# Overlapping the last attention chunk's output projection with the first chunk of the second feed-forward pass

A Trainium2 kernel in raw Bass, reviewed for correctness before it was run.

## The reference

~~~python
import numpy as np
import jax
import jax.numpy as jnp
def _softmax(x, axis=-1):
    return jax.nn.softmax(x, axis=axis)
def _gelu(x):
    return jax.nn.gelu(x, approximate=True)
def _silu(x):
    return jax.nn.silu(x)
def _sigmoid(x):
    return jax.nn.sigmoid(x)
def _layernorm(x, axis=-1, eps=1e-05):
    m = jnp.mean(x, axis=axis, keepdims=True)
    v = jnp.var(x, axis=axis, keepdims=True)
    return (x - m) / jnp.sqrt(v + eps)
def _scatter_add(tgt, idx, src, axis=0):
    return tgt.at[idx].add(src)
def _segment_sum(src, seg, n):
    return jax.ops.segment_sum(src, seg, n)
kernel_name = 'mk_macaron_d1_jaxref_r8_4b6b0a'
def setup_inputs(seed: int=0):
    np.random.seed(seed)
    _w = jnp.asarray
    def _L0_attn_setup():
        import jax, jax.numpy as jnp
        import numpy as np
        import math
        D_MODEL = 256
        NUM_HEAD = 16
        HEAD_DIM = D_MODEL // NUM_HEAD
        def _trunc_normal(key, shape, std):
            return jax.random.truncated_normal(key, -3.0, 3.0, shape, dtype=jnp.float32) * std
        key = jax.random.key(seed)
        kx, kp, ko = jax.random.split(key, 3)
        b, s = (4, 256)
        x = jax.random.normal(kx, (b, s, D_MODEL), dtype=jnp.float32)
        sigma_p = math.sqrt(2.0 / (D_MODEL + 3 * D_MODEL))
        w_project = _trunc_normal(kp, (3 * D_MODEL, D_MODEL), sigma_p)
        sigma_o = math.sqrt(2.0 / (D_MODEL + D_MODEL))
        w_out = _trunc_normal(ko, (D_MODEL, D_MODEL), sigma_o)
        return {'x': x, 'w_project': w_project, 'w_out': w_out}
    _L0_attn_in = _L0_attn_setup()
    def _L0_ffn_setup():
        import jax, jax.numpy as jnp
        import numpy as np
        BLOCK_SIZE = 32
        HIDDEN_SIZE = 256
        MLP_DIM = 2048
        NVFP4_LUT = jnp.array([0.0, 0.5, 1.0, 1.5, 2.0, 3.0, 4.0, 6.0, 0.0, -0.5, -1.0, -1.5, -2.0, -3.0, -4.0, -6.0], dtype=jnp.float32)
        def dequant_nvfp4(W_packed, scales, block=BLOCK_SIZE):
            N = W_packed.shape[0]
            low = W_packed & 15
            high = W_packed >> 4 & 15
            idx = jnp.stack([low, high], axis=-1).reshape(N, -1)
            vals = NVFP4_LUT[idx]
            K = vals.shape[1]
            vals = vals.reshape(N, K // block, block) * scales[:, :, None]
            return vals.reshape(N, K)
        key = jax.random.key(seed)
        ks = jax.random.split(key, 7)
        x = jax.random.normal(ks[0], (4, 32, HIDDEN_SIZE), dtype=jnp.float32)
        gate_W_packed = jax.random.randint(ks[1], (MLP_DIM, HIDDEN_SIZE // 2), 0, 32, dtype=jnp.int32)
        gate_scales = jax.random.uniform(ks[2], (MLP_DIM, HIDDEN_SIZE // BLOCK_SIZE), dtype=jnp.float32) * 0.1 + 0.001
        up_W_packed = jax.random.randint(ks[3], (MLP_DIM, HIDDEN_SIZE // 2), 0, 32, dtype=jnp.int32)
        up_scales = jax.random.uniform(ks[4], (MLP_DIM, HIDDEN_SIZE // BLOCK_SIZE), dtype=jnp.float32) * 0.1 + 0.001
        down_W_packed = jax.random.randint(ks[5], (HIDDEN_SIZE, MLP_DIM // 2), 0, 32, dtype=jnp.int32)
        down_scales = jax.random.uniform(ks[6], (HIDDEN_SIZE, MLP_DIM // BLOCK_SIZE), dtype=jnp.float32) * 0.1 + 0.001
        return {'x': x, 'gate_W_packed': gate_W_packed, 'gate_scales': gate_scales, 'up_W_packed': up_W_packed, 'up_scales': up_scales, 'down_W_packed': down_W_packed, 'down_scales': down_scales}
    _L0_ffn_in = _L0_ffn_setup()
    _d = {'L0_attn_x': _L0_attn_in['x'], 'L0_attn_w_project': _L0_attn_in['w_project'], 'L0_attn_w_out': _L0_attn_in['w_out'], 'L0_ffn_gate_W_packed': _L0_ffn_in['gate_W_packed'], 'L0_ffn_gate_scales': _L0_ffn_in['gate_scales'], 'L0_ffn_up_W_packed': _L0_ffn_in['up_W_packed'], 'L0_ffn_up_scales': _L0_ffn_in['up_scales'], 'L0_ffn_down_W_packed': _L0_ffn_in['down_W_packed'], 'L0_ffn_down_scales': _L0_ffn_in['down_scales']}
    _x0 = _d['L0_attn_x']
    _d['L0_attn_x'] = jax.random.normal(jax.random.fold_in(jax.random.key(seed), 1), (1, 2048, 256), dtype=_x0.dtype)
    del _x0
    return _d
def reference(L0_attn_x, L0_attn_w_project, L0_attn_w_out, L0_ffn_gate_W_packed, L0_ffn_gate_scales, L0_ffn_up_W_packed, L0_ffn_up_scales, L0_ffn_down_W_packed, L0_ffn_down_scales):
    def _L0_attn_ref(x, w_project, w_out):
        import jax, jax.numpy as jnp
        import numpy as np
        import math
        D_MODEL = 256
        NUM_HEAD = 16
        HEAD_DIM = D_MODEL // NUM_HEAD
        def _trunc_normal(key, shape, std):
            return jax.random.truncated_normal(key, -3.0, 3.0, shape, dtype=jnp.float32) * std
        b, s, d = x.shape
        qkv = jnp.einsum('bsd,od->bso', x, w_project)
        qkv = qkv.reshape(b, s, 3, NUM_HEAD, HEAD_DIM)
        qkv = jnp.transpose(qkv, (2, 0, 3, 1, 4))
        q, k, v = (qkv[0], qkv[1], qkv[2])
        att = jnp.einsum('bhqd,bhkd->bhqk', q, k) / math.sqrt(HEAD_DIM)
        causal = jnp.triu(jnp.ones((s, s), dtype=bool), k=1)
        att = jnp.where(causal[None, None, :, :], jnp.float32(-1000000000.0), att)
        att = jax.nn.softmax(att, axis=-1)
        out = jnp.einsum('bhqk,bhkd->bhqd', att, v)
        out = jnp.transpose(out, (0, 2, 1, 3)).reshape(b, s, d)
        return jnp.einsum('bsd,od->bso', out, w_out)
    def _L0_ffn_ref(x, gate_W_packed, gate_scales, up_W_packed, up_scales, down_W_packed, down_scales):
        import jax, jax.numpy as jnp
        import numpy as np
        BLOCK_SIZE = 32
        HIDDEN_SIZE = 256
        MLP_DIM = 2048
        NVFP4_LUT = jnp.array([0.0, 0.5, 1.0, 1.5, 2.0, 3.0, 4.0, 6.0, 0.0, -0.5, -1.0, -1.5, -2.0, -3.0, -4.0, -6.0], dtype=jnp.float32)
        def dequant_nvfp4(W_packed, scales, block=BLOCK_SIZE):
            N = W_packed.shape[0]
            low = W_packed & 15
            high = W_packed >> 4 & 15
            idx = jnp.stack([low, high], axis=-1).reshape(N, -1)
            vals = NVFP4_LUT[idx]
            K = vals.shape[1]
            vals = vals.reshape(N, K // block, block) * scales[:, :, None]
            return vals.reshape(N, K)
        B, S, H = x.shape
        xt = x.reshape(B * S, H)
        Wg = dequant_nvfp4(gate_W_packed, gate_scales)
        Wu = dequant_nvfp4(up_W_packed, up_scales)
        Wd = dequant_nvfp4(down_W_packed, down_scales)
        gate = jnp.einsum('th,nh->tn', xt, Wg)
        up = jnp.einsum('th,nh->tn', xt, Wu)
        gelu = jnp.tanh(0.7978845608028654 * (gate + 0.044715 * gate ** 3)) * gate * 0.5 + gate * 0.5
        inter = gelu * up
        out = jnp.einsum('tn,hn->th', inter, Wd)
        return out.reshape(B, S, H)
    x = L0_attn_x
    x = x + 0.5 * _L0_ffn_ref(_layernorm(x, axis=-1), L0_ffn_gate_W_packed, L0_ffn_gate_scales, L0_ffn_up_W_packed, L0_ffn_up_scales, L0_ffn_down_W_packed, L0_ffn_down_scales)
    x = x + _L0_attn_ref(_layernorm(x, axis=-1), L0_attn_w_project, L0_attn_w_out)
    x = x + 0.5 * _L0_ffn_ref(_layernorm(x, axis=-1), L0_ffn_gate_W_packed, L0_ffn_gate_scales, L0_ffn_up_W_packed, L0_ffn_up_scales, L0_ffn_down_W_packed, L0_ffn_down_scales)
    return x
_drawn_inputs = setup_inputs
def setup_inputs(seed=0):
    import zlib
    import numpy as np
    out = dict(_drawn_inputs(seed))
    spreads = {}
    factors = {'L0_attn_w_project': 4.753, 'L0_attn_w_out': 4.92}
    for name, (base, spread) in spreads.items():
        noise = np.random.default_rng([zlib.crc32(name.encode()), seed]).standard_normal(out[name].shape)
        drawn = base * np.exp(spread * noise) if base else spread * noise
        out[name] = jnp.asarray(drawn.astype(out[name].dtype))
    for name, factor in factors.items():
        out[name] = (out[name] * factor).astype(out[name].dtype)
    return out
~~~

## The kernel before

This version passed the check below.

Parts that the change does not touch are left out, as marked.

~~~python
import concourse.bass as bass
from concourse import mybir
from contextlib import ExitStack
def macaron_block(nc, x, w_project, w_out, gate_packed, gate_scales, up_packed, up_scales,
                  down_packed, down_scales, out):
    f32, f16, i32 = mybir.dt.float32, mybir.dt.float16, mybir.dt.int32
    ALU, ACT, AX = mybir.AluOpType, mybir.ActivationFunctionType, mybir.AxisListType
    P = 128
    T, D = x.shape[1], x.shape[2]
    F = gate_packed.shape[0]
    BLK = D // gate_scales.shape[1]
    HEADS, HD = 16, D // 16
    TT = T // P
    CT = 512
    NCH = T // CT
    TPC = CT // P
    NT = F // P
    KT = D // P
    NJ = NT // 2
    EPS = 1e-5
    GH = 4
    NG = HEADS // GH
    NPAIR = HEADS // 2
    BIG = 30000.0
    MSCALE = 256.0
    MSCALE_PAIR = 0x5C005C00
    EXP_SCALE = float(HD) ** -0.5
    X_POW, W_POW, P_POW, V_POW = 11, 12, 14, 6
    I_POW = -8
    FP4_POW = 14
    ctx = ExitStack()
    with ctx:
        def sb(name, shape, dt):
            return ctx.enter_context(nc.sbuf_tensor(name, shape, dt))
        def sem(name):
            return ctx.enter_context(nc.semaphore(name))
# ... lines 37 to 94 left out
        qk_dram = nc.dram_tensor("qk_split", [2, 4, P, T], f16, kind="Internal").ap()
        ps = ctx.enter_context(nc.psum_tensor("ps", [P, 8 * 512], f32))
# ... lines 97 to 128 left out
        NPIECE = 4
# ... lines 130 to 132 left out
        W_BANKS = 2
        FIRST_PIECES = 2
# ... lines 135 to 139 left out
        POWER_TILE, PROJ_TILE = 3, 6
        DECODE_AHEAD = 4
        LEAD = 1700
# ... lines 143 to 146 left out
        NGRP = NG * NCH
# ... lines 148 to 204 left out
        LN_STEP = first_step[NG + 1] + 1
# ... lines 206 to 210 left out
        def _(sp):
# ... lines 212 to 234 left out
            def load_queries(c):
                if c >= 2:
                    sp.wait_ge(s_score, GH * first_step[NG * (c - 1)])
                for half in range(2):
                    for row in range(3):
# ... lines 240 to 260 left out
            for n in range(NGRP):
                c, g = n // NG, n % NG
                sp.wait_ge(s_slot_read, place['rows', n])
                for a in range(2):
                    r = 64 * a + 3 * HD
# ... lines 266 to 277 left out
            sp.wait_ge(s_store, 16 * NCH)
        def normalise(pool, own, job, chunk):
            pool.wait_ge(s_stats, job + 1)
            own(pool.tensor_scalar(neg_mean[:, :], mv[:, :, 0], -1.0, None, ALU.mult))
            own(pool.tensor_scalar(rstd[:, :], mv[:, :, 1], EPS, 2.0 ** (-2 * X_POW), ALU.add, ALU.mult))
            own(pool.tensor_tensor(rstd[:, :], rstd[:, :], minus_half[:, :], ALU.pow))
            if job:
                pool.wait_ge(s_xt, job)
            for n in range(TPC):
                last = pool.tensor_scalar(yn[:, n, :], xres[:, D * (TPC * chunk + n):D * (TPC * chunk + n + 1)],
# ... lines 288 to 290 left out
        def _(pool):
            step = [0]
            def own(ins):
                ins.then_inc(s_pool, 1)
                step[0] += 1
                pool.wait_ge(s_pool, step[0])
            own(pool.memset(ident[:, :], 0.0))
            pool.affine_select(out=ident[:, :], in_=ident[:, :], compare_op=ALU.not_equal, fill=1.0,
                               base=0, pattern=[[-1, P]], channel_multiplier=1).then_inc(s_const, 1)
            own(pool.memset(minus_half[:, :], -0.5))
            own(pool.memset(ident16[:, :], 0.0))
# ... lines 302 to 349 left out
            pool.affine_select(out=tri_a[:, :], in_=tri_a[:, :], compare_op=ALU.is_gt, fill=0.0,
                               base=0, pattern=[[-1, P]], channel_multiplier=1)
            last = pool.affine_select(out=tri_b[:, :], in_=tri_b[:, :], compare_op=ALU.is_gt, fill=0.0,
                                      base=0, pattern=[[1, P]], channel_multiplier=-1)
            last.then_inc(s_const, 1)
            pool.wait_ge(s_const, 2)
            pool.wait_ge(s_wt, len(groups))
            pool.memset(v1[:, :, :, :], 1.0)
            pool.memset(kflat, MSCALE_PAIR).then_inc(s_ones, 1)
            pool.wait_ge(s_ones, 1)
            for job in range(2, 3 * NCH):
                normalise(pool, own, job, job % NCH)
                if job == NCH + 1:
                    pool.wait_ge(s_down_done, 1 + TPC * NCH)
                    pool.memset(qflat.bitcast(i32), 0).then_inc(s_qzero, 1)
# ... lines 365 to 367 left out
        def group_banks(k):
            kind, j = groups[k]
            src = w_bank(k).rearrange("p (k n) -> p k n", k=KT)
            if kind in ("gate", "up", "proj"):
                w = {"gate": wg, "up": wu, "proj": wp}[kind]
                return src, [w[:, s, :, 256 * j:256 * j + 256] for s in range(2)]
            w, a = (wd, 2 * j) if kind == "down" else (wo, 0)
            return src, [w[:, a:a + 2, D * s:D * s + D] for s in range(2)]
        def down_bank(n):
            return bank(4 + n % 2)
        XT_BANKS = ps[:, 6 * 512:8 * 512].rearrange("p (k t) -> p k t", k=KT)
        def copy_o(act, n, t):
            c, g = n // NG, n % NG
            if c and g == 0:
                act.wait_ge(s_slot, place["o", TPC * c - 1])
            act.wait_ge(s_pv, t)
            act.activation(oT[:, g, :], bank(3), ACT.Copy).then_inc(s_o, 1)
        @block.scalar
        def _(act):
            for k in range(NCH):
                if k == 1:
                    act.wait_ge(s_packed[1], 16)
                act.dma_start(xres[:, TPC * D * k:TPC * D * (k + 1)].rearrange("p (n d) -> p n d", d=D),
                              x[0, CT * k:CT * (k + 1), :].rearrange("(n p) d -> p n d", p=P)).then_inc(s_x[k], 16)
            act.sem_inc(s_gelu, 1)
            def weights_high(k):
                src, (high, _) = group_banks(k)
                act.wait_ge(s_wt, k + 1)
                act.activation(high, src, ACT.Copy).then_inc(s_wh, 1)
            def x_high(job, buf=0):
                act.wait_ge(s_xt, job + 1)
                act.activation(xT[:, buf, 0, :, :], XT_BANKS, ACT.Copy).then_inc(s_xh, 1)
            def ffn_chunk(cc, job, first=False):
                for n in range(NT):
                    act.wait_ge(s_gate, cc * NT + (n + 1))
                    act.wait_ge(s_prod, cc * NT + (1 if n < 3 else n - 1))
                    act.activation(gelu_ring[:, n % 3, :], bank(n % 2), ACT.Gelu_apprx_tanh,
                                   scale=gelu_in[:, 0:1]).then_inc(s_gelu, 1)
                    for k in behind[n] if first else ():
                        weights_high(k)
                if job is not None:
                    x_high(job)
            for k in range(2 * FIRST_PIECES):
                weights_high(k)
                if k == 3:
                    x_high(0)
            ffn_chunk(0, 1, first=True)
            with act.Fori(1, NCH - 1) as c:
                ffn_chunk(c, c + 1)
            ffn_chunk(NCH - 1, NCH)
            for c in range(NCH):
                if c >= 2:
                    act.wait_ge(s_qk_out, 16 * (c - 1))
                for m in range(4):
                    act.wait_ge(s_qk_ps, 4 * c + m + 1)
                    act.activation(qk_flat[:, c % 2, 0, m, :], bank(m % 2), ACT.Copy,
                                   scale=s_qk[:, 0:1]).then_inc(s_qkh, 1)
                if c < NCH - 1:
                    x_high(NCH + c + 1, (c + 1) % 2)
                for n in range(TPC):
                    act.wait_ge(s_v_ps, TPC * c + n + 1)
                    act.activation(v1[:, TPC * c + n, :, 0:HD],
                                   bank(2 + n % 2, D).rearrange("p (h e) -> p h e", e=HD), ACT.Copy,
                                   scale=2.0 ** (V_POW - X_POW - P_POW)).then_inc(s_v, 1)
            act.wait_ge(s_qk_out, 16 * NCH)
            for t, (n, c, g, j) in enumerate(steps):
                if n and t == first_step[n]:
                    read_o = (n - 1, t)
                else:
                    read_o = None
                q0 = max(0, P * (j - TPC * c))
                for h in range(GH):
                    b = GH * t + h
                    act.wait_ge(s_score, b + 1)
                    if b >= 8:
                        act.wait_ge(s_pv, (b - 8) // GH + 1)
                    act.activation(wreg[:, b % 8, 0:CT - q0], bank(b % 3, CT - q0), ACT.Exp,
                                   scale=EXP_SCALE).then_inc(s_p, 1)
                if read_o is not None:
                    copy_o(act, *read_o)
            copy_o(act, NGRP - 1, len(steps))
            with act.Fori(0, NCH - 1) as c:
                ffn_chunk(c + NCH, c + (2 * NCH + 1))
            ffn_chunk(2 * NCH - 1, None)
        @block.vector
        def _(dve):
            step = [0]
            def own(ins):
                ins.then_inc(s_dve, 1)
                step[0] += 1
                dve.wait_ge(s_dve, step[0])
            dve.sem_inc(s_prod, 1)
            dve.sem_inc(s_resid, 1)
            dve.wait_ge(s_scales, 48)
            for k, s in enumerate((sg, su, sd)):
                last = dve.tensor_reduce(amax[:, k:k + 1], s[:, :, :].rearrange("p a b -> p (a b)"), AX.X,
                                         ALU.max, apply_absolute_value=True)
            last.then_inc(s_amax, 1)
            def statistics(chunk, n):
                dve.bn_stats(stats[:, n, :], xres[:, bass.ds(chunk * (TPC * D) + n * D, D)]).then_inc(s_dve, 1)
            def aggregate():
                for n in range(TPC):
                    last = dve.bn_aggr(mv[:, n, :], stats[:, n, :])
# ... lines 471 to 475 left out
            def decode(n):
# ... lines 477 to 480 left out
                if m < 2:
                    w = nat[:, 512 * q:512 * q + 512]
                else:
                    w = nat.rearrange("p (k c) -> p k c", k=KT)[:, :, 256 * q:256 * q + 256]
                def like(t):
                    return t if m < 2 else t.rearrange("p (k c) -> p k c", k=KT)
                if n >= 2:
                    dve.wait_ge(s_vals, n - 1)
                for k in range(2):
                    dve.tensor_scalar(like(code_pair[n % 2][k]), w, 28 - 4 * k, 3, ALU.logical_shift_left,
                                      ALU.arith_shift_right).then_inc(s_dve, 1)
                for k in range(2):
                    step[0] += 1
                    dve.wait_ge(s_dve, step[0])
                    c = code_pair[n % 2][k]
                    last = dve.tensor_scalar(c, c, -0x72000000, None, ALU.bitwise_and)
# ... lines 497 to 510 left out
            for n in range(TPC):
                statistics(0, n)
            step[0] += TPC
            dve.wait_ge(s_dve, step[0])
            aggregate()
            decode(1)
            dve.tensor_scalar(kappa[:, :], pow_i[:, 0:1], 2.0 ** (I_POW - X_POW - W_POW), None, ALU.mult)
            dve.tensor_scalar(gelu_in[:, :], pow_r[:, 0:1], 2.0 ** (-X_POW - W_POW), None, ALU.mult)
            own(dve.tensor_scalar(tmp1[:, :], pow_r[:, 0:1], pow_r[:, 1:2], 0.5 * 2.0 ** (-I_POW - W_POW),
                                  ALU.mult, ALU.mult))
            own(dve.tensor_scalar(s_down[:, :], tmp1[:, :], pow_r[:, 2:3], None, ALU.mult))
            def projections_powers():
                dve.wait_ge(s_amax_all, 2)
                powers(slice(3, 5), P_POW)
                dve.tensor_scalar(s_qk[:, :], pow_r[:, 3:4], 2.0 ** (-X_POW - P_POW), None, ALU.mult)
                dve.tensor_scalar(s_out[:, :], pow_r[:, 3:4], pow_r[:, 4:5], 2.0 ** (-V_POW - P_POW),
                                  ALU.mult, ALU.mult).then_inc(s_scaled, 1)
            def x_low(job, buf=0):
                dve.wait_ge(s_xh, job + 1)
                dve.tensor_tensor(xT[:, buf, 1, :, :], XT_BANKS, xT[:, buf, 0, :, :], ALU.subtract).then_inc(s_xl, 1)
            FFN_STEPS = TPC
            def ffn_chunk(cc, c, job, chunk, base, first=False):
                def low(n):
                    if first:
                        return
                    dve.wait_ge(s_ihigh, cc * NT + (n + 1))
                    dve.tensor_tensor(inter[:, 1, n, :], prod_ring[:, n % 3, :], inter[:, 0, n, :],
                                      ALU.subtract).then_inc(s_inter, 1)
                dve.wait_ge(s_down_done, cc * TPC + 1)
                for n in range(NT):
                    if n >= 3:
                        dve.wait_ge(s_inter, cc * NT + (n - 2))
                    dve.wait_ge(s_up, cc * NT + (n + 1))
                    dve.wait_ge(s_gelu, cc * NT + (n + 2))
                    dve.scalar_tensor_tensor(out=prod_ring[:, n % 3, :], in0=bank(2 + n % 2),
                                             scalar=kappa[:, 0:1], in1=gelu_ring[:, n % 3, :],
                                             op0=ALU.mult, op1=ALU.mult).then_inc(s_prod, 1)
                    if job is not None and n == 4 + TPC:
                        dve.wait_ge(s_dve, step[0] if first else base + TPC)
                    if n:
                        low(n - 1)
                    dve.wait_ge(s_prod, cc * NT + (n + 2))
                    dve.tensor_copy(inter[:, 0, n, :], prod_ring[:, n % 3, :]).then_inc(s_ihigh, 1)
                    if job is not None and 4 <= n < 4 + TPC:
                        if n == 4:
                            dve.wait_ge(s_yn, job)
                        statistics(chunk, n - 4)
                        if first:
                            step[0] += 1
                    if job is not None and n == 4 + TPC:
                        aggregate()
                    if first:
                        if behind[n] and behind[n][0] // 2 + DECODE_AHEAD < 3 * NPIECE:
                            decode(behind[n][0] // 2 + DECODE_AHEAD)
                        if n == POWER_TILE:
                            projections_powers()
                        for k in behind[n]:
                            weights_low(k)
                low(NT - 1)
                if job is not None:
                    x_low(job)
                for n in range(TPC):
                    dve.wait_ge(s_down_done, cc * TPC + (n + 2))
                    dst = xres[:, bass.ds(c * (TPC * D) + n * D, D)]
                    dve.scalar_tensor_tensor(out=half_sum[:, n % 2, :], in0=down_bank(n)[:, D:2 * D],
                                             scalar=s_down[:, 0:1], in1=dst, op0=ALU.mult,
                                             op1=ALU.add).then_inc(s_half, 1)
                    dve.wait_ge(s_half, cc * TPC + (n + 1))
                    dve.scalar_tensor_tensor(out=dst, in0=down_bank(n)[:, 0:D], scalar=s_down[:, 0:1],
                                             in1=half_sum[:, n % 2, :], op0=ALU.mult,
                                             op1=ALU.add).then_inc(s_resid, 1)
            decode(2)
            weights_low(0)
            weights_low(1)
            decode(3)
            weights_low(2)
            weights_low(3)
            x_low(0)
            decode(4)
            dve.wait_ge(s_proj_in, 16)
            dve.tensor_reduce(amax[:, 3:4], proj_nat, AX.X, ALU.max, apply_absolute_value=True)
            dve.wait_ge(s_out_in, 16)
            dve.tensor_reduce(amax[:, 4:5], out_nat, AX.X, ALU.max,
                              apply_absolute_value=True).then_inc(s_amax, 1)
            decode(5)
            for k in range(1, NCH):
                dve.wait_ge(s_x[k], 16)
            ffn_chunk(0, 0, 1, 1, None, first=True)
            with dve.Fori(1, NCH - 1) as c:
                ffn_chunk(c, c, c + 1, c + 1, (c - 1) * FFN_STEPS + step[0])
            step[0] += FFN_STEPS * (NCH - 2)
            ffn_chunk(NCH - 1, NCH - 1, NCH, 0, step[0])
            step[0] += FFN_STEPS
            slot, read = [0], [0]
            def maxima(kind, n, unit):
                c, r = n // NG, n % 2
                at = 4 + 2 * (slot[0] % 2)
                if kind == "statistics":
                    dve.wait_ge(s_slot_read, place["project", TPC - 1])
                    for k in range(TPC):
                        statistics(0, k)
                    step[0] += TPC
                    dve.wait_ge(s_dve, step[0])
                    aggregate()
                    return
                if kind == "negate":
                    dve.wait_ge(s_slot_read, read[0])
                    m = m_part[:, r, 0, :]
                    if c >= 2:
# ... lines 620 to 627 left out
                if kind == "o":
                    o = bank(at).rearrange("p (h e) -> p h e", e=32)
                    own(dve.reciprocal(recip[:, r, :], o[:, :, HD]))
                    dve.tensor_tensor(att[:, r, :].rearrange("p (h e) -> p h e", e=HD), o[:, :, 0:HD],
                                      recip[:, r, :].unsqueeze(2).to_broadcast([P, HEADS, HD]), ALU.mult)\
                       .then_inc(s_slot_read, 1)
                elif kind == "split":
                    src = bank(at, D).rearrange("p (k t) -> p k t", k=KT)
                    own(dve.tensor_copy(attT[:, r, 0, :, :], src))
                    dve.tensor_tensor(attT[:, r, 1, :, :], src, attT[:, r, 0, :, :], ALU.subtract)\
                       .then_inc(s_slot_read, 1)
                elif kind == "project":
                    dst = xres[:, D * n:D * n + D]
                    own(dve.scalar_tensor_tensor(out=half_sum[:, r, :], in0=bank(at, D, D), scalar=s_out[:, 0:1],
                                                 in1=dst, op0=ALU.mult, op1=ALU.add))
                    dve.scalar_tensor_tensor(out=dst, in0=bank(at, D), scalar=s_out[:, 0:1],
                                             in1=half_sum[:, r, :], op0=ALU.mult,
                                             op1=ALU.add).then_inc(s_slot_read, 1)
                elif kind == "transpose":
                    src = ps[:, 512 * at:512 * at + 1024].rearrange("p (k t) -> p k t", k=KT)
# ... lines 648 to 650 left out
                    dve.tensor_tensor(xT[:, 0, 1, :, :], src, xT[:, 0, 0, :, :], ALU.subtract)\
                       .then_inc(s_slot_read, 1)
                    dve.wait_ge(s_slot_read, place[kind, n])
                    dve.sem_inc(s_xl, 1)
                elif kind == "rows":
                    if n >= 2:
                        dve.wait_ge(s_mdma[r], 16 * 2 * (n // 2))
                    dve.tensor_copy(m_rows[:, r, :], ps[0:32, 512 * at:512 * at + P // 2].bitcast(f16))\
                       .then_inc(s_slot_read, 1)
                else:
                    segs, width, (part, q, h, cnt) = unit
                    if cnt == 2:
                        src = ps[:, 512 * at:512 * at + 1024].rearrange("p (a n) -> p a n", a=2)[:, :, 0:width]
                    else:
                        src = ps[:, 512 * at:512 * at + width].rearrange("p (a n) -> p a n", a=1)
                    col = 8 * (h % 2) + TPC * (h // 2) + q
                    dve.tensor_reduce(m_part[:, r, part, col:col + 8 * (cnt - 1) + 1:8], src, AX.X, ALU.max)\
                       .then_inc(s_slot_read, 1)
                    read[0] = slot[0] + 1
                slot[0] += 1
            for c in range(NCH):
                if c < NCH - 1:
                    dve.wait_ge(s_yn, NCH + c + 1)
                    for n in range(TPC):
                        statistics(c + 1, n)
                    step[0] += TPC
                    dve.wait_ge(s_dve, step[0])
                    aggregate()
                for m in range(4):
                    dve.wait_ge(s_qkh, 4 * c + m + 1)
                    dve.scalar_tensor_tensor(out=qk_flat[:, c % 2, 1, m, :], in0=bank(m % 2), scalar=s_qk[:, 0:1],
                                             in1=qk_flat[:, c % 2, 0, m, :], op0=ALU.mult,
                                             op1=ALU.subtract).then_inc(s_qkl, 1)
                    if c == NCH - 1:
                        for u in early[m]:
                            maxima(*u)
                if c < NCH - 1:
                    x_low(NCH + c + 1, (c + 1) % 2)
            for k in range(4, 4 + TPC):
                for u in early[k]:
                    maxima(*u)
            dve.wait_ge(s_v, TT)
            dve.memset(bank(3), 0.0).then_inc(s_o, 1)
            for t in range(len(steps) + 1):
                for u in plan[t]:
                    maxima(*u)
            dve.wait_ge(s_slot_read, len(in_slots))
            with dve.Fori(0, NCH - 1) as c:
                ffn_chunk(c + NCH, c, c + (2 * NCH + 1), c + 1, c * FFN_STEPS + step[0])
            ffn_chunk(2 * NCH - 1, NCH - 1, None, None, None)
        @block.tensor
        def _(pe):
            pe.sem_inc(s_down_done, 1)
            pe.wait_ge(s_const, 1)
            def transpose_weights(k):
                kind, j = groups[k]
                dst = w_bank(k)
                if kind in ("gate", "up", "down"):
                    n = k // 2
                    pe.wait_ge(s_vals, n + 1)
                else:
                    pe.wait_ge(s_scaled, 3)
                if k >= W_BANKS:
                    pe.wait_ge(s_wl, k - W_BANKS + 1)
                for a in range(2):
                    for kt in range(KT):
                        if kind in ("gate", "up"):
                            v = vals[n % 4].rearrange("p (r k j) -> p r k j", r=4, k=2)
                            src, at = v[:, 2 * (j % 2) + a, kt, :], D * kt + P * a
                        elif kind == "down":
                            v = vals[n % 4].rearrange("p (r k j) -> p r k j", r=2, k=2)
                            src, at = v[:, a, kt, P * (j % 2):P * (j % 2) + P], D * kt + P * a
                        elif kind == "proj":
                            v = proj_nat.rearrange("p (m j k) -> p m j k", m=6, k=2)
                            src, at = v[:, 2 * j + a, :, kt], D * kt + P * a
                        else:
                            v = out_nat.rearrange("p (m k j) -> p m k j", m=2, k=2)
                            src, at = v[:, a, kt, :], D * kt + P * a
                        last = pe.transpose(dst[:, at:at + P], src, ident[:, :])
                last.then_inc(s_wt, 1)
            def transpose_x(job):
                pe.wait_ge(s_yn, job + 1)
                for n in range(TPC):
                    v = yn[:, n, :].rearrange("p (j k) -> p j k", k=KT)
                    for kt in range(KT):
                        last = pe.transpose(XT_BANKS[:, kt, P * n:P * n + P], v[:, :, kt], ident[:, :])
                last.then_inc(s_xt, 1)
            def three_passes(dst, w, cols, buf=0):
                for kt in range(KT):
                    pe.matmul(dst, w[:, 0, kt, cols], xT[:, buf, 0, kt, :], start=(kt == 0), stop=False)
                    pe.matmul(dst, w[:, 0, kt, cols], xT[:, buf, 1, kt, :], start=False, stop=False)
                    last = pe.matmul(dst, w[:, 1, kt, cols], xT[:, buf, 0, kt, :], start=False, stop=(kt == KT - 1))
                return last
            def ffn_chunk(cc, job_here, job, first=False):
                pe.wait_ge(s_xl, job_here + 1)
                for n in range(NT):
                    cols = slice(P * n, P * n + P)
                    if first:
                        pe.wait_ge(s_wl, groups.index(("up", n // 2)) + 1)
                    pe.wait_ge(s_gelu, cc * NT + (1 if n < 2 else n))
                    three_passes(bank(n % 2), wg, cols).then_inc(s_gate, 1)
                    pe.wait_ge(s_prod, cc * NT + (1 if n < 2 else n))
                    three_passes(bank(2 + n % 2), wu, cols).then_inc(s_up, 1)
                    for k in behind[n] if first else ():
                        transpose_weights(k)
                if job is not None:
                    transpose_x(job)
                if first:
                    pe.wait_ge(s_wl, len(groups))
                for m in range(TPC):
                    pe.wait_ge(s_resid, cc * TPC + (1 if m < 2 else m))
                    tok = slice(P * m, P * m + P)
                    for n in range(NT):
                        if m == 0:
                            pe.wait_ge(s_inter, cc * NT + (n + 1))
                        pe.matmul(down_bank(m), inter[:, 0, n, tok], wd[:, n, :], start=(n == 0), stop=False)
                        last = pe.matmul(down_bank(m)[:, 0:D], inter[:, 1, n, tok], wd[:, n, 0:D],
                                         start=False, stop=(n == NT - 1))
                    last.then_inc(s_down_done, 1)
            for k in range(2 * FIRST_PIECES):
                transpose_weights(k)
                if k == 3:
                    transpose_x(0)
            ffn_chunk(0, 0, 1, first=True)
            with pe.Fori(1, NCH - 1) as c:
                ffn_chunk(c, c, c + 1)
            ffn_chunk(NCH - 1, NCH - 1, NCH)
            slot = [0]
            def planned(kind, n, unit):
                if kind in ("negate", "statistics"):
                    return
                c, g = n // NG, n % NG
                at = 4 + 2 * (slot[0] % 2)
                if slot[0] >= 2:
                    pe.wait_ge(s_slot_read, slot[0] - 1)
                if kind == "o":
                    i, q = n // TPC, n % TPC
                    pe.wait_ge(s_o, 1 + NG * (i + 1))
                    for g in range(NG):
                        last = pe.transpose(bank(at, P, P * g), oT[:, g, P * q:P * q + P], ident[:, :])
                elif kind == "split":
                    pe.wait_ge(s_slot_read, place["o", n])
                    for kt in range(KT):
                        last = pe.transpose(bank(at, P, P * kt), att[:, n % 2, P * kt:P * kt + P], ident[:, :])
                elif kind == "project":
                    pe.wait_ge(s_slot_read, place["split", n])
                    for kt in range(KT):
                        pe.matmul(bank(at), attT[:, n % 2, 0, kt, :], wo[:, kt, :], start=(kt == 0), stop=False)
                        last = pe.matmul(bank(at, D), attT[:, n % 2, 1, kt, :], wo[:, kt, 0:D],
                                         start=False, stop=(kt == KT - 1))
                elif kind == "transpose":
                    pe.wait_ge(s_yn, n + 1)
# ... lines 803 to 806 left out
                elif kind == "rows":
                    pe.wait_ge(s_mneg, n + 1)
                    last = pe.transpose(ps[0:32, 512 * at:512 * at + P // 2].bitcast(f16),
                                        m_split[:, n % 2, :, :, :].rearrange("p a s k -> p (a s k)"), ident16[:, :])
                else:
                    if g == 0 and unit[2][1:3] == (0, 0) and unit[2][0] == 0:
                        pe.wait_ge(s_kstack[c], 16 * 6)
                        pe.wait_ge(s_qstack[c], 16 * (6 if c < 2 else 8))
                    for k, (h, i, k0, k1) in enumerate(unit[0]):
                        pair = 2 * g + h // 2
                        for m in range(k0, k1, 512):
# ... lines 818 to 821 left out
                            last = pe.matmul(dst, qreg[:, c % 2, h % 2, pair, q0:q0 + P], kreg[:, pair, m:m + w],
                                             start=True, stop=not 0 <= diag < w)
                            if 0 <= diag < w:
                                last = masked(dst[:, diag:diag + P], tri_a)
                last.then_inc(s_slot, 1)
                slot[0] += 1
            def masked(dst, tri):
                return pe.matmul(dst, tri[:, :], big_id[:, :], start=False, stop=True)
            def scores(t, h):
                n, c, g, j = steps[t]
                b = GH * t + h
                if b >= 3:
                    pe.wait_ge(s_p, b - 2)
                pair = 2 * g + h // 2
                q0 = max(0, P * (j - TPC * c))
                dst = bank(b % 3, CT - q0)
                diag = j >= TPC * c
                last = pe.matmul(dst, kreg[:, pair, P * j:P * j + P], qreg[:, c % 2, h % 2, pair, q0:CT],
                                 start=True, stop=not diag)
                if diag:
                    last = masked(dst[:, 0:P], tri_b)
                last.then_inc(s_score, 1)
            def weighted_values(t):
                n, c, g, j = steps[t]
                q0 = max(0, P * (j - TPC * c))
                if j == 0:
                    pe.wait_ge(s_o, n + 1)
                for h in range(GH):
                    b = GH * t + h
                    pe.wait_ge(s_p, b + 1)
                    last = pe.matmul(bank(3, CT - q0, q0)[32 * h:32 * h + HD + 1, :], v1[:, j, GH * g + h, :],
                                     wreg[:, b % 8, 0:CT - q0], start=(j == 0), stop=(j == TPC * (c + 1) - 1))
                last.then_inc(s_pv, 1)
            for c in range(NCH):
# ... lines 856 to 859 left out
                for m in range(4):
# ... lines 861 to 863 left out
                    if c == NCH - 1:
                        for u in early[m]:
                            planned(*u)
                if c < NCH - 1:
                    transpose_x(NCH + c + 1)
                for n in range(TPC):
# ... lines 870 to 872 left out
                    for kt in range(KT):
                        cols = slice(2 * D, 3 * D)
                        pe.matmul(dst, xT[:, c % 2, 0, kt, tok], wp[:, 0, kt, cols], start=(kt == 0), stop=False)
                        pe.matmul(dst, xT[:, c % 2, 0, kt, tok], wp[:, 1, kt, cols], start=False, stop=False)
                        last = pe.matmul(dst, xT[:, c % 2, 1, kt, tok], wp[:, 0, kt, cols], start=False,
                                         stop=(kt == KT - 1))
                    last.then_inc(s_v_ps, 1)
                    if c == NCH - 1:
                        for u in early[4 + n]:
                            planned(*u)
            pe.wait_ge(s_qkl, 4 * NCH)
            pe.wait_ge(s_v, TT)
            for t in range(len(steps)):
                if t == first_step[steps[t][0]]:
                    n = steps[t][0]
                    pe.wait_ge(s_mdma[n % 2], 16 * 2 * (n // 2 + 1))
                parts = [lambda: (scores(t, 0), scores(t, 1)), lambda: scores(t, 2), lambda: scores(t, 3)]
                if t:
                    parts.insert(2, lambda: weighted_values(t - 1))
                for k, part in enumerate(parts):
                    part()
                    for u in plan[t][len(plan[t]) * k // len(parts):len(plan[t]) * (k + 1) // len(parts)]:
                        planned(*u)
            weighted_values(len(steps) - 1)
            for u in plan[len(steps)]:
                planned(*u)
            pe.wait_ge(s_slot_read, len(in_slots))
            with pe.Fori(0, NCH - 1) as c:
                ffn_chunk(c + NCH, c + 2 * NCH, c + (2 * NCH + 1))
            ffn_chunk(2 * NCH - 1, 3 * NCH - 1, None)
_INS = ["L0_attn_x", "L0_attn_w_project", "L0_attn_w_out", "L0_ffn_gate_W_packed", "L0_ffn_gate_scales",
        "L0_ffn_up_W_packed", "L0_ffn_up_scales", "L0_ffn_down_W_packed", "L0_ffn_down_scales"]
def kernel(**inputs):
    import numpy as _np
    import concourse.bacc as _bacc
    from concourse import mybir as _mybir
    from concourse.bass_utils import run_bass_kernel_spmd as _run
    nc = _bacc.Bacc("TRN2", target_bir_lowering=False, num_devices=1)
    arrays, args = {}, []
    for name in _INS:
        a = _np.ascontiguousarray(inputs[name])
        arrays[f"in_{name}"] = a
        args.append(nc.dram_tensor(f"in_{name}", a.shape, _mybir.dt.from_np(a.dtype), kind="ExternalInput").ap())
    shape = inputs["L0_attn_x"].shape
    args.append(nc.dram_tensor("out_x", shape, _mybir.dt.float32, kind="ExternalOutput").ap())
    macaron_block(nc, *args)
    r = _run(nc, [arrays], core_ids=[0])
    return r.results[0]["out_x"]
~~~

## The change

After the last score step, the transposes, normalisation splits and output projections of the final 512-token chunk ran alone, and the second feed-forward pass started only once they had drained. This version peels chunk 0 of that pass out of the loop on ScalarE, VectorE and TensorE. It issues at most one remaining attention unit after each of the 16 gate/up tiles, through a new `rest` argument. The feed-forward tiles use PSUM banks 0–3 and the attention units banks 4–7, so both proceed together until chunk 1's transposes and the down projection need the upper banks.

~~~diff
--- before.py
+++ after.py
@@ -445,9 +445,10 @@
                                    scale=EXP_SCALE).then_inc(s_p, 1)
                 if read_o is not None:
                     copy_o(act, *read_o)
             copy_o(act, NGRP - 1, len(steps))
-            with act.Fori(0, NCH - 1) as c:
+            ffn_chunk(NCH, 2 * NCH + 1)
+            with act.Fori(1, NCH - 1) as c:
                 ffn_chunk(c + NCH, c + (2 * NCH + 1))
             ffn_chunk(2 * NCH - 1, None)
         @block.vector
         def _(dve):
@@ -528,9 +529,9 @@
             def x_low(job, buf=0):
                 dve.wait_ge(s_xh, job + 1)
                 dve.tensor_tensor(xT[:, buf, 1, :, :], XT_BANKS, xT[:, buf, 0, :, :], ALU.subtract).then_inc(s_xl, 1)
             FFN_STEPS = TPC
-            def ffn_chunk(cc, c, job, chunk, base, first=False):
+            def ffn_chunk(cc, c, job, chunk, base=None, first=False, rest=()):
                 def low(n):
                     if first:
                         return
                     dve.wait_ge(s_ihigh, cc * NT + (n + 1))
@@ -545,21 +546,23 @@
                     dve.scalar_tensor_tensor(out=prod_ring[:, n % 3, :], in0=bank(2 + n % 2),
                                              scalar=kappa[:, 0:1], in1=gelu_ring[:, n % 3, :],
                                              op0=ALU.mult, op1=ALU.mult).then_inc(s_prod, 1)
                     if job is not None and n == 4 + TPC:
-                        dve.wait_ge(s_dve, step[0] if first else base + TPC)
+                        dve.wait_ge(s_dve, step[0] if base is None else base + TPC)
                     if n:
                         low(n - 1)
                     dve.wait_ge(s_prod, cc * NT + (n + 2))
                     dve.tensor_copy(inter[:, 0, n, :], prod_ring[:, n % 3, :]).then_inc(s_ihigh, 1)
                     if job is not None and 4 <= n < 4 + TPC:
                         if n == 4:
                             dve.wait_ge(s_yn, job)
                         statistics(chunk, n - 4)
-                        if first:
+                        if base is None:
                             step[0] += 1
                     if job is not None and n == 4 + TPC:
                         aggregate()
+                    for u in rest[n:n + 1]:
+                        maxima(*u)
                     if first:
                         if behind[n] and behind[n][0] // 2 + DECODE_AHEAD < 3 * NPIECE:
                             decode(behind[n][0] // 2 + DECODE_AHEAD)
                         if n == POWER_TILE:
@@ -594,9 +597,9 @@
                               apply_absolute_value=True).then_inc(s_amax, 1)
             decode(5)
             for k in range(1, NCH):
                 dve.wait_ge(s_x[k], 16)
-            ffn_chunk(0, 0, 1, 1, None, first=True)
+            ffn_chunk(0, 0, 1, 1, first=True)
             with dve.Fori(1, NCH - 1) as c:
                 ffn_chunk(c, c, c + 1, c + 1, (c - 1) * FFN_STEPS + step[0])
             step[0] += FFN_STEPS * (NCH - 2)
             ffn_chunk(NCH - 1, NCH - 1, NCH, 0, step[0])
@@ -690,14 +693,16 @@
                 for u in early[k]:
                     maxima(*u)
             dve.wait_ge(s_v, TT)
             dve.memset(bank(3), 0.0).then_inc(s_o, 1)
-            for t in range(len(steps) + 1):
+            for t in range(len(steps)):
                 for u in plan[t]:
                     maxima(*u)
+            dve.wait_ge(s_slot_read, len(in_slots) - len(plan[len(steps)]))
+            ffn_chunk(NCH, 0, 2 * NCH + 1, 1, rest=plan[len(steps)])
             dve.wait_ge(s_slot_read, len(in_slots))
-            with dve.Fori(0, NCH - 1) as c:
-                ffn_chunk(c + NCH, c, c + (2 * NCH + 1), c + 1, c * FFN_STEPS + step[0])
+            with dve.Fori(1, NCH - 1) as c:
+                ffn_chunk(c + NCH, c, c + (2 * NCH + 1), c + 1, (c - 1) * FFN_STEPS + step[0])
             ffn_chunk(2 * NCH - 1, NCH - 1, None, None, None)
         @block.tensor
         def _(pe):
             pe.sem_inc(s_down_done, 1)
@@ -740,9 +745,9 @@
                     pe.matmul(dst, w[:, 0, kt, cols], xT[:, buf, 0, kt, :], start=(kt == 0), stop=False)
                     pe.matmul(dst, w[:, 0, kt, cols], xT[:, buf, 1, kt, :], start=False, stop=False)
                     last = pe.matmul(dst, w[:, 1, kt, cols], xT[:, buf, 0, kt, :], start=False, stop=(kt == KT - 1))
                 return last
-            def ffn_chunk(cc, job_here, job, first=False):
+            def ffn_chunk(cc, job_here, job, first=False, rest=()):
                 pe.wait_ge(s_xl, job_here + 1)
                 for n in range(NT):
                     cols = slice(P * n, P * n + P)
                     if first:
@@ -752,8 +757,12 @@
                     pe.wait_ge(s_prod, cc * NT + (1 if n < 2 else n))
                     three_passes(bank(2 + n % 2), wu, cols).then_inc(s_up, 1)
                     for k in behind[n] if first else ():
                         transpose_weights(k)
+                    for u in rest[n:n + 1]:
+                        planned(*u)
+                if rest:
+                    pe.wait_ge(s_slot_read, len(in_slots))
                 if job is not None:
                     transpose_x(job)
                 if first:
                     pe.wait_ge(s_wl, len(groups))
@@ -893,12 +902,12 @@
                     part()
                     for u in plan[t][len(plan[t]) * k // len(parts):len(plan[t]) * (k + 1) // len(parts)]:
                         planned(*u)
             weighted_values(len(steps) - 1)
-            for u in plan[len(steps)]:
-                planned(*u)
-            pe.wait_ge(s_slot_read, len(in_slots))
-            with pe.Fori(0, NCH - 1) as c:
+            pe.wait_ge(s_p, GH * len(steps))
+            pe.wait_ge(s_o, 1 + NGRP)
+            ffn_chunk(NCH, 2 * NCH, 2 * NCH + 1, rest=plan[len(steps)])
+            with pe.Fori(1, NCH - 1) as c:
                 ffn_chunk(c + NCH, c + 2 * NCH, c + (2 * NCH + 1))
             ffn_chunk(2 * NCH - 1, 3 * NCH - 1, None)
 _INS = ["L0_attn_x", "L0_attn_w_project", "L0_attn_w_out", "L0_ffn_gate_W_packed", "L0_ffn_gate_scales",
         "L0_ffn_up_W_packed", "L0_ffn_up_scales", "L0_ffn_down_W_packed", "L0_ffn_down_scales"]
~~~

## The check

The check is the build for the chip, then a run in the instruction-level simulator with its race detector on. The run must end, and the outputs must be finite and agree with the reference within bounds. The ways it can end:

A. it passes
B. a data race: two accesses to the same memory (SBUF, PSUM or DRAM) that nothing orders, a PSUM bank conflict among them
C. a semaphore race: a wait that different increments can meet, or an increment or clear that is not ordered with a wait and can change what the wait sees
D. deadlock or hang: instructions wait on each other for ever, whether the build finds the cycle, the simulator stops, or the run times out
E. NaN or inf turns up in an output or on the way
F. wrong values: finite, but they differ from the reference by more than the check allows
G. a read of memory that was never written or still holds another tile's data, or an access out of bounds
H. the build refuses the kernel: no space, an operand or instruction that the hardware rules do not allow, or a check of the builder such as low-precision accumulation
I. the chip stops the program with an error

## The review, before the run

Sizes: NCH = 4, TPC = 4, NT = 16, NG = 4, NGRP = 16.

**PSUM banks 0–3.** Scores used banks 0–2 and were read by the exps. Bank 3 held the weighted values and was read by `copy_o`. Gate tiles now write banks 0/1 and up tiles 2/3. `pe.wait_ge(s_p, GH * len(steps))` covers every exp. `pe.wait_ge(s_o, 1 + NGRP)` covers the memset's increment plus all 16 copies, so bank 3 is free. Both values are the full totals, so no partial mix of increments can meet them.

**PSUM banks 4–7.** Units alternate between `at` = 4 and 6. `pe.wait_ge(s_slot_read, slot[0] - 1)` still guards reuse. XT_BANKS (6–7) and the down banks (4–5) are first written after `if rest: pe.wait_ge(s_slot_read, len(in_slots))`, which precedes `transpose_x(job)`. The Trainium skill's PSUM page makes overlap in one bank and quadrant an error even on disjoint columns. Here the banks differ.

**Deadlock.** VectorE at tile n needs up(n), gelu(n), then unit n. TensorE has issued all of these by the end of its own tile n. TensorE's gate(n+1) needs gelu(n-1), and up(n+1) needs product n-1. A split that waits for `place["o", n]` waits for a unit at an earlier tile, which VectorE can finish without later TensorE work. No cycle forms.

**Unit count.** `rest[n:n+1]` serves at most 16 units, and any beyond that would never run, so the `len(in_slots)` wait would hang. Four tokens (12–15) times o, split and project gives 12. The planner is not shown, but the earlier chunks' units have later score steps to use.

**s_dve counting.** `base is None` now selects the Python counter. In chunk NCH the four `statistics` each add one, and each `own` in a unit adds one. The wait at n = 8 therefore uses the true total. The following loop uses `(c - 1) * FFN_STEPS + step[0]`, in which `(c - 1) * FFN_STEPS` starts at zero for c = 1. The earlier call with an explicit base still adds FFN_STEPS by hand.

**Trips.** The peeled chunk, c = 1 and 2, and the final chunk make four on all three engines. Jobs 9, 10 and 11 are each produced once. The `s_xl` wait for chunk NCH is 9, met by the in-attention transpose unit.

**SBUF reuse.**
- `half_sum` is shared by project and the residual. The last project's `s_slot_read` reaches TensorE before the down matmuls, and VectorE waits for `s_down_done` before writing it again.
- `xres`: the projections write tokens 12–15, statistics read chunk 1, and the residual writes chunk 0. Chunk 3's statistics come at c = 2, after the final `s_slot_read` wait.
- `mv` and `stats`: `dve.wait_ge(s_yn, job)` with job 9 shows that normalisation 8 has read `mv`, behind its own wait on `s_stats` for the aggregation that read `stats`.
- `inter` has the size of `qreg` (32 KiB), and the pool's zeroing waits for all first-pass down matmuls, so they probably share storage. VectorE writes `inter` only after `s_up`, which follows every score matmul in TensorE order.
- `xT` buffer 0 is rewritten only after `s_xt` 10, behind all gate/up reads on TensorE.

**Closures.** `maxima` and `planned` are defined after `ffn_chunk`, but earlier calls have an empty `rest`. They exist when the peeled call runs.

**Numerics.** The operations and the accumulation order within each group are unchanged. Each unit's matmuls stay in their own bank, so no start flag clears an open feed-forward group.

**Least trust.** The allocations of `oT`, `att` and `attT` are hidden. If one overlaid `gelu_ring` or `prod_ring`, the new overlap would race. The `s_qk_out` wait before the exps suggests that the overlay is `wreg` on `qk_flat`. That would be harmless, because `wreg`'s last read precedes the first gate matmul.

A 0.84, B 0.06, C 0.01, D 0.04, E 0.01, F 0.02, G 0.01, H 0.01, I 0.00

Forecast: A.

## The result

The version passed the check.

## Which parts matter

Each of these was run through the same check:

- the change without its part at lines 756 to 900 (from `if job is not None:`) of the kernel before: deadlocked ("DeadlockException: Deadlock detected! / simulate(): machine quiescent with 12 timeline(s) still parked — deadlock: /   core 0 I-11246: parked on DeviceAcquire { device: Engine { engine: PE, component: WAIT_STAGE }, role: OTHER, parts: DeviceParts { mask: 65535, mode: 0 } }")

## Why

**What the runs decide.** The full change passed. The one reduced run left out the TensorE part from `if job is not None:` to line 900 and deadlocked. VectorE and ScalarE then had the new order while TensorE kept the old one.

The places in code order, for that run:
- VectorE waits for `len(in_slots) - len(plan[len(steps)])` slot reads, then enters the peeled chunk. With cc = NCH = 4, tile 0 has `dve.wait_ge(s_up, cc * NT + (n + 1))`, a wait for 65. It stands before `for u in rest[n:n + 1]:`, so no remaining unit has been read yet.
- TensorE, in the old order, has `for u in plan[len(steps)]:` before any tile of the second pass. The first pass brought `s_up` to 64.

TensorE's third remaining unit, at the latest, asks through `pe.wait_ge(s_slot_read, slot[0] - 1)` for the read of the first. With fewer units, the wait for `len(in_slots)` stops it. So TensorE waits for a read that VectorE places after tile 0's product, and VectorE waits for the 65th up tile, which TensorE places after all units. The message says that the machine went quiescent with an instruction parked on PE's `WAIT_STAGE`. It names no semaphore, so this chain comes from the code.

**Why the full version does not lock.** Both engines place unit n after tile n. At tile n VectorE needs up(n), gelu(n) and unit n, all of which TensorE and ScalarE can reach without tile n+1. TensorE's up(n+1) waits for product n-1, and the gate(n+1) before it for gelu(n-1). A unit that asks for an earlier unit's read finds it at an earlier tile on VectorE. Moving the units on one engine alone is the slip that the reduced run shows.

**Banks 0–3.** The exps of banks 0–2 are finished by `pe.wait_ge(s_p, GH * len(steps))`. `weighted_values(len(steps) - 1)` already waits for the same value, so this line repeats an ordering. Bank 3 is last read by `copy_o`, and `pe.wait_ge(s_o, 1 + NGRP)` orders that before up tile 1 writes it. Without this wait, the printed code would leave it to a unit of kind `o` at tile 0, if the planner puts one there, since it asks for `1 + NG * (i + 1)`, which is 17 for i = 3. Not run.

**Banks 4–7.** Units alternate between 4 and 6. `transpose_x` writes 6–7 and the down projection writes 4–5, both after `if rest:` and its wait for all slot reads. Dropping that wait could let a transpose overwrite a unit still being read. If there are only 12 units, up(15), which waits for product 13, would already follow the last read. Not run.

**`s_dve`.** The remaining units call `own`, and the chunk adds four statistics increments. `own` counts itself in `step[0]`, `if base is None:` adds the four there, and the loop then starts from `(c - 1) * FFN_STEPS + step[0]`. Had the four been left out of `step[0]`, later `own` waits could pass early and lose their same-engine ordering. Not run.

**Not settled.** The planner is left out, so the number and order of the remaining units are inferred. `rest[n:n+1]` serves at most 16. The SBUF allocations are left out too; that no overlay conflicts rests on the pass with the race detector on. The reduced run removes several TensorE lines at once, so it does not test the `s_p`, `s_o` or final slot wait singly.

## On a chip

No chip run is shown. The Trainium skill's PSUM page says that two engines in one bank and quadrant at once raise an error and can corrupt data, so the new overlap rests on the bank split and the semaphore waits in the code holding under real timing. Whether the overlap saves time rests on nothing shown.

## The review in hindsight

The review forecast the pass and was right. The deciding step was the deadlock paragraph: "TensorE has issued all of these by the end of its own tile n", with gate(n+1) and up(n+1) traced back to gelu(n-1) and product n-1. The reduced run shows that this is one place where the change could break, since keeping the old TensorE order against the new VectorE order locks the machine.

The bank paragraphs also hold against the printed lines. The review did not remark that the `s_p` wait repeats the last wait of `weighted_values`, which changes no conclusion. Its count of 12 units was an inference about a planner that is left out, and it said so. One slip is small: the quoted sentence counts gelu(n) among what TensorE issues, though ScalarE issues it, after gate(n) and product n-3. The conclusion stands.

## What to carry to other kernels

When work is moved into another loop so that two streams overlap, move it to the same place in the order of every engine that hands it over. In the reduced run, one engine issued the units before the tiles while the other read them after the first tile, and the machine stopped. For each step, list what each engine needs before it and confirm that the supplier can reach it without waiting for that step or a later one. Then find the first reuse of every PSUM bank that the moved work still holds, and the wait that precedes it.
